# A change to a kernel

A Trainium2 kernel in raw Bass for eight cores. Each change is traced through the code before it is run; then its result is given, and at the end why.

## The inputs

The reference program's inputs, by name, type and shape, before any split over the cores:

~~~text
L0_attn_a_x: float32 [16, 1024, 256]
L0_attn_a_Wq: float32 [256, 128]
L0_attn_a_bq: float32 [128]
L0_attn_a_Wk: float32 [256, 128]
L0_attn_a_bk: float32 [128]
L0_attn_a_Wv: float32 [256, 128]
L0_attn_a_bv: float32 [128]
L0_attn_a_Wg: float32 [256, 128]
L0_attn_a_bg: float32 [128]
L0_attn_a_Wo: float32 [128, 256]
L0_attn_a_bo: float32 [256]
L0_attn_a_gamma: float32 [256]
L0_attn_a_beta: float32 [256]
L0_attn_b_conv_w: float32 [256, 1, 4]
L0_attn_b_conv_b: float32 [256]
L0_attn_b_Win: float32 [256, 80]
L0_attn_b_b_in: float32 [80]
L0_attn_b_Wout: float32 [16, 256]
L0_attn_b_b_out: float32 [256]
L0_attn_b_A_log: float32 [16]
L0_ffn_w_gate: float32 [704, 256]
L0_ffn_w_up: float32 [704, 256]
L0_ffn_w_down: float32 [256, 704]
~~~

## The kernel

This version passes the check below. Parts that the changes do not touch are left out, as marked.

~~~python
from contextlib import ExitStack
import concourse.bass as bass
from concourse import mybir
F32 = mybir.dt.float32
F16 = mybir.dt.float16
BF16 = mybir.dt.bfloat16
I32 = mybir.dt.int32
ALU = mybir.AluOpType
ACT = mybir.ActivationFunctionType
AX_X = mybir.AxisListType.X
P = 128
CORES = 8
# ... lines 13 to 21 left out
def live(n, count):
    return 0 <= n < count
# ... lines 24 to 27 left out
def broadcast(ap, shape):
    return ap.to_broadcast(list(shape))
class WeightQuantizer:
    GATE, UP, DOWN = range(3)
    def __init__(self, nc, ctx, ident, ident16, w_gate, w_up, w_down, gateT, upT, downT, downT_low, units, floors,
                 peak_bank, turn_banks):
        def sb(name, shape, dtype=F32):
            return ctx.enter_context(nc.sbuf_tensor(f"w_{name}", shape, dtype))
        def sem(name):
            return ctx.enter_context(nc.semaphore(f"w_{name}"))
        self.nc, self.ident, self.ident16 = nc, ident, ident16
        self.w_gate, self.w_up, self.w_down = w_gate, w_up, w_down
        self.gateT, self.upT, self.downT, self.downT_low = gateT, upT, downT, downT_low
        self.units, self.floors = units, floors
        self.inter, self.hidden = w_gate.shape
# ... lines 43 to 45 left out
        self.starts = [sum(t * k for t, k in self.jobs[:j]) for j in range(3)]
        total = sum(t * k for t, k in self.jobs)
# ... lines 48 to 57 left out
        self.loaded = [sem(f"loaded{j}") for j in range(3)]
        self.scaled, self.peaked, self.inverse_ready = sem("scaled"), sem("peaked"), sem("inverse_ready")
        self.peaks_turned, self.peak_ready, self.unit_spread, self.lift_ready = (
            sem("peaks_turned"), sem("peak_ready"), sem("unit_spread"), sem("lift_ready"))
        self.t_ready, self.magic_ready, self.rounded, self.quantized = (
            sem("t_ready"), sem("magic_ready"), sem("rounded"), sem("quantized"))
        self.turned, self.high_ready, self.low_ready = sem("turned"), sem("high_ready"), sem("low_ready")
        self.rounds = self.turn_rounds()
        self.last = len(self.rounds) - 1
# ... lines 67 to 85 left out
    def scales_on_vector(self, dve):
# ... lines 87 to 101 left out
        for column, part, first, end in ((self.GATE, slice(0, half), 0, middle + per_tile), (self.GATE, slice(half, P), 0, middle),
                                         (self.UP, slice(0, half), middle + per_tile, up_end), (self.UP, slice(half, P), middle, up_end),
                                         (self.DOWN, slice(0, P), up_end, self.scale.shape[1])):
            nc.vector.tensor_reduce(self.peaks[part, column:column + 1], self.scale[part, first:end], AX_X,
# ... lines 106 to 117 left out
    def powers_on_tensor(self, pe):
        pe.wait_ge(self.peak_ready, 2)
        self.nc.tensor.matmul(self.unit_ps, broadcast(self.peak_bits[:].bitcast(F32), [3, P]), self.ident[0:3, 0:3],
                              start=True, stop=True).then_inc(self.unit_spread, 1)
    LIFTED = 12
    def lifts_on_vector(self, dve):
# ... lines 124 to 141 left out
        nc.vector.tensor_scalar(self.floors[:, XB:XB + IB], broadcast(products[:, 1:2], [P, IB]), H_LIFT * SCALE_FLOOR, None,
                                ALU.mult).then_inc(ready, 1)
    def multiply_on_pool(self, pool, j):
# ... lines 145 to 149 left out
        self.nc.gpsimd.tensor_tensor(self.t[:, j % 2, 0:t * k].rearrange("p (b e) -> p b e", e=QBLOCK),
                                     self.rows(j).rearrange("p (b e) -> p b e", e=QBLOCK),
                                     broadcast(self.blocks(self.inverse, j).unsqueeze(2), [P, blocks, QBLOCK]),
# ... lines 153 to 159 left out
    def round_on_vector(self, dve, j, part):
# ... lines 161 to 173 left out
        for i in range(tiles):
            dest = self.rows(j)[:, i * k:(i + 1) * k] if j < 2 else self.down[:, i, 0:k]
            last = nc.vector.scalar_tensor_tensor(
                dest.rearrange("p (b e) -> p b e", e=QBLOCK),
                tt[:, i * k:(i + 1) * k].rearrange("p (b e) -> p b e", e=QBLOCK), -(1.0 - NUDGE),
                broadcast(self.blocks(self.scale, j)[:, i * per_row:(i + 1) * per_row].unsqueeze(2), [P, per_row, QBLOCK]),
# ... lines 180 to 185 left out
    def turn_rounds(self):
# ... lines 187 to 189 left out
        for first, count in chunks_of(len(row_tiles), 4):
            for c in range(self.hidden // P):
                turns = [(self.rows(j)[:, m * self.hidden + c * P:m * self.hidden + (c + 1) * P], slice(i * P, (i + 1) * P))
                         for i, (j, m) in enumerate(row_tiles[first:first + count])]
                leaves = []
                for weight, dest, lo, hi in ((self.GATE, self.gateT, 0, edge), (self.UP, self.upT, edge, 2 * edge)):
                    begin, end = max(lo, first * P), min(hi, (first + count) * P)
                    if begin < end:
                        parts = [dest[:, o, c, begin - lo:end - lo] for o in range(2)]
                        leaves.append((weight, slice(begin - first * P, end - first * P), *parts))
                rounds.append((turns, max(j for j, _ in row_tiles[first:first + count]) + 1, leaves))
        D = self.hidden
        for first, count in chunks_of(self.downT.shape[1], 2):
            turns = []
            for c in range(first, first + count):
                at = (c - first) * D
# ... lines 206 to 208 left out
            rounds.append((turns, 3, [(self.DOWN, slice(0, count * D), self.downT[:, first:first + count],
                                       self.downT_low[:, first:first + count])]))
        return rounds
    def highs_through(self, r):
        return sum(len(leaves) for _, _, leaves in self.rounds[:r + 1])
    def lows_through(self, r):
        return self.highs_through(r)
    def bank(self, r):
        return self.turn_banks[:, r % self.turn_banks.shape[1]]
    def shaped(self, ap, like):
        return ap if len(like.shape) == 2 else ap.rearrange("p (a b) -> p a b", b=like.shape[2])
    def turn_on_tensor(self, pe, r):
        turns, jobs, _ = self.rounds[r]
        pe.wait_ge(self.quantized, jobs)
        before = r - self.turn_banks.shape[1]
# ... lines 224 to 228 left out
        last.then_inc(self.turned, 1)
    def high_on_scalar(self, act, r):
        act.wait_ge(self.turned, r + 1)
        act.wait_ge(self.lift_ready, self.LIFTED)
        for weight, cols, high, _ in self.rounds[r][2]:
            self.nc.scalar.activation(high, self.shaped(self.bank(r)[:, cols], high), ACT.Identity,
                                      scale=self.lift[:, weight:weight + 1]).then_inc(self.high_ready, 1)
    def low_on_vector(self, dve, r):
        leaves = self.rounds[r][2]
        dve.wait_ge(self.high_ready, self.highs_through(r))
        for weight, cols, high, low in leaves:
            self.nc.vector.scalar_tensor_tensor(low, self.shaped(self.bank(r)[:, cols], high), self.lift[:, weight:weight + 1], high,
                                                ALU.mult, ALU.subtract).then_inc(self.low_ready, 1)
def gated_attention(nc, ctx, banks, ident, level_masks, load_constants, load_state_space, later_loads, quantizer_of, x_in, x_res, Wq, bq, Wk, bk, Wv, bv, Wg, bg, Wo, bo, gamma, beta):
    batches, seq, D = x_in.shape
    S = Wq.shape[1]
# ... lines 245 to 248 left out
    DC = D // P
# ... lines 250 to 255 left out
    def sb(name, shape):
        return ctx.enter_context(nc.sbuf_tensor(name, shape, F32))
    def sem(name):
        return ctx.enter_context(nc.semaphore(name))
    w_qkg = sb("w_qkg", [P, 3, DC, S])
    w_v = sb("w_v", [P, DC, S])
# ... lines 262 to 277 left out
    normT = sb("normT", [P, DC, G])
# ... lines 279 to 294 left out
    constants_in, weights_in, biases_in, output_in, later_in = (
        sem("constants_in"), sem("a_weights_in"), sem("a_biases_in"), sem("a_output_in"), sem("later_in"))
    x_loaded = [sem(f"x_loaded{i}") for i in range(2)]
    constants = sem("a_constants")
    bn_ready, x_stats, x_rstd_ready, norm_ready = sem("bn_ready"), sem("x_stats"), sem("x_rstd_ready"), sem("norm_ready")
    x_eps_ready, y_eps_ready = sem("x_eps_ready"), sem("y_eps_ready")
    x_shift_ready = sem("x_shift_ready")
    normT_done, normT_ready = sem("normT_done"), sem("normT_ready")
    q_done, k_done, g_done, v_done = sem("q_done"), sem("k_done"), sem("g_done"), sem("v_done")
    q_ready, k_ready, g_ready, v_ready = sem("q_ready"), sem("k_ready"), sem("g_ready"), sem("v_ready")
    level_done, decay_ready = sem("level_done"), sem("decay_ready")
    masked_ready, diagonal_ready = sem("masked_ready"), sem("diagonal_ready")
    off_ready, scores_ready = sem("off_ready"), sem("scores_ready")
    keys_done, keys_ready, update_done, state_ready = sem("keys_done"), sem("keys_ready"), sem("update_done"), sem("state_ready")
    out_done, outT_ready, y_done, y_ready = sem("out_done"), sem("outT_ready"), sem("y_done"), sem("y_ready")
    ybn_ready, y_stats, y_rstd_ready, z_ready = sem("ybn_ready"), sem("y_stats"), sem("y_rstd_ready"), sem("z_ready")
    y_shift_ready, scaled_ready = sem("y_shift_ready"), sem("scaled_ready")
    beta_ready, bo_ready, x1_ready = sem("beta_ready"), sem("bo_ready"), sem("x1_ready")
# ... lines 313 to 358 left out
    def gpsimd(pool):
# ... lines 360 to 364 left out
        def step(k, p, parts=ALL):
            if k == 0:
                pool.wait_ge(biases_in, BIASES)
            if live(k, groups):
                pool.wait_ge(norm_ready, k + 1)
                xk = x_res[:, bass.ds(k * T, T), :]
                nc.gpsimd.tensor_tensor(xk, xk, broadcast(beta_all[:].unsqueeze(1), [P, T, D]),
# ... lines 372 to 374 left out
                nc.gpsimd.tensor_tensor(residual[:, p], norm[:], broadcast(bo_all[:].unsqueeze(1), [P, T, D]),
                                        ALU.add).then_inc(bo_ready, 1)
            if 1 in parts and live(k - 2, groups):
# ... lines 378 to 387 left out
            if live(k + 1, groups):
# ... lines 389 to 399 left out
            if 2 in parts and live(k - 2, groups):
# ... lines 401 to 403 left out
                nc.gpsimd.tensor_tensor(y[:], y[:], broadcast(gamma_all[:].unsqueeze(1), [P, T, D]),
# ... lines 405 to 408 left out
    def tensor(pe):
# ... lines 410 to 454 left out
        def project(which, bank, c, done):
            last = nc.tensor.matmul(proj_ps[:, bank, :], w_qkg[:, which, c], normT[:, c],
                                    start=c == 0, stop=c == DC - 1)
            if c == DC - 1:
                last.then_inc(done, 1)
        def v_product(tiles, n, final):
            for t in tiles:
                for c in range(DC):
                    last = nc.tensor.matmul(proj_ps[:, 2, t * S:(t + 1) * S], normT[:, c, t * P:(t + 1) * P],
                                            w_v[:, c], start=c == 0, stop=c == DC - 1)
# ... lines 465 to 473 left out
        def step(k, p, parts=ALL):
            a, b = live(k, groups), live(k - 1, groups)
# ... lines 476 to 485 left out
            if 0 in parts and live(k - 2, groups):
                y_product(k - 2)
            for i in range(2, 8):
                if a and i in (3, 4):
                    transposes(k, p, i - 3)
                for half in range(HALVES):
# ... lines 492 to 495 left out
                    if a and i == 4:
                        pe.wait_ge(normT_ready, DC * k + half + 1)
# ... lines 498 to 527 left out
            if b:
                pe.wait_ge(scores_ready, n + 1)
                for c in range(T):
                    first = r == 0 and c == 0
                    out = out_ps[:, c * P:(c + 1) * P]
                    last = nc.tensor.matmul(out, v[:, r, c], scoresT[:, c], start=True, stop=first)
                    if not first:
# ... lines 535 to 539 left out
    def scalar(act):
# ... lines 541 to 545 left out
        def step(k, p, parts=ALL):
            if 0 in parts and live(k - 2, groups):
# ... lines 548 to 551 left out
            if live(k, groups):
                act.wait_ge(x_shift_ready, k + 1)
                act.wait_ge(x_loaded[p], 8 * (k - p) + 16)
                if k >= 1:
                    act.wait_ge(normT_done, DC * k)
# ... lines 557 to 563 left out
                for c in range(DC):
                    act.wait_ge(normT_done, DC * k + c + 1)
# ... lines 566 to 578 left out
            if 2 in parts and live(k - 2, groups):
# ... lines 580 to 585 left out
            if live(k, groups):
                act.wait_ge(g_done, k + 1)
                nc.scalar.activation(g[:, p], proj_ps[:, 1], ACT.Sigmoid, bias=b_qkg[:, 2:3]).then_inc(g_ready, 1)
            if live(k - 1, groups):
# ... lines 590 to 606 left out
    def vector(dve):
        def decay(n, p, i, half):
# ... lines 609 to 627 left out
            nc.vector.tensor_tensor(both, both, broadcast(gates.rearrange("p b h -> p h b").unsqueeze(3), [P, 2, nb, m]),
# ... lines 629 to 631 left out
        def step(k, p, parts=ALL):
            b, c = live(k - 1, groups), 1 in parts and live(k - 2, groups)
            ahead = live(k + 1, groups)
# ... lines 635 to 648 left out
            if 0 in parts and live(k - 3, groups):
# ... lines 650 to 662 left out
            if c:
                dve.wait_ge(y_ready, k - 1)
                for t in range(T):
                    last = nc.vector.bn_stats(ybn[:, t], y[:, t])
# ... lines 667 to 672 left out
            if c:
                for t in range(T):
                    last = nc.vector.bn_aggr(y_mv[:, t], ybn[:, t])
# ... lines 676 to 682 left out
            def statistics(tiles):
                if ahead:
                    for t in tiles:
                        nc.vector.bn_stats(bn[:, t], tile(k + 1, t)).then_inc(bn_ready, 1)
# ... lines 687 to 695 left out
            if ahead:
                for t in range(T):
                    last = nc.vector.bn_aggr(x_mv[:, 1 - p, t], bn[:, t])
# ... lines 699 to 709 left out
            if b:
# ... lines 711 to 713 left out
                nc.vector.tensor_tensor(
                    masked[:], small_ps[:, 0:SMALL * T * BASE].rearrange("p (l t e) -> p l t e", l=SMALL, t=T),
                    broadcast(level_masks[:].unsqueeze(2), [P, SMALL, T, BASE]), ALU.mult).then_inc(masked_ready, 1)
# ... lines 717 to 725 left out
            if live(k, groups):
# ... lines 727 to 729 left out
                nc.vector.tensor_tensor(v[:, p], proj_ps[:, 2].rearrange("p (t s) -> p t s", s=S),
                                        broadcast(bv_all[:].unsqueeze(1), [P, T, S]), ALU.add).then_inc(v_ready, 1)
# ... lines 732 to 754 left out
class StateSpaceWeights:
    KINDS = 3
    def __init__(self, nc, ctx, conv_w, Win, A_log, Wout):
        def sb(what, shape):
            return ctx.enter_context(nc.sbuf_tensor(f"s_{what}", shape, F32))
        D, self.taps = conv_w.shape[0], conv_w.shape[2]
        self.N = A_log.shape[0]
        self.DC = D // P
        self.E = (Win.shape[1] - self.N) // 2 // self.N
        self.rows = (self.KINDS - 1) * QUADRANT + self.N
        assert self.E == 2
        self.w_in, self.w_mean = sb("w_in", [P, self.DC, Win.shape[1]]), sb("w_mean", [P, self.DC, self.rows])
        self.tap, self.conv_b = sb("tap", [P, self.DC, self.taps]), sb("conv_b", [P, self.DC])
# ... lines 768 to 770 left out
        self.loads = 6 + self.DC + self.E
    def load(self, sp, loaded, conv_w, conv_b, Win, b_in, Wout, b_out, A_log):
        N, E = self.N, self.E
        sp.dma_start(self.w_in[:], Win.rearrange("(c p) n -> p c n", p=P)).then_inc(loaded, 16)
        sp.dma_start(self.tap[:], conv_w.rearrange("(c p) o k -> p c (o k)", p=P)).then_inc(loaded, 16)
        for c in range(self.DC):
# ... lines 777 to 783 left out
def feed_forwards_and_state_space(nc, ctx, banks, before, ident, ident16, x_res, gateT, upT, downT, downT_low, units, floors, ssm, seq, out_view):
    tiles, D = x_res.shape[1], x_res.shape[2]
    inter = gateT.shape[3]
    DC = D // P
    half = inter // 2
    XB, HB = D // QBLOCK, inter // QBLOCK
    B = HB + XB
    W = inter + D
# ... lines 792 to 794 left out
    BANK = banks.shape[2]
    edge = inter - BANK
    H_BEHIND, Y_BEHIND = 3, 6
# ... lines 798 to 801 left out
    LEFT = (TAPS - 1) // 2
# ... lines 803 to 817 left out
    PAIRS = per_half // 2
    PAIR_STEP = [step + 1 + i for step in SCAN_STEP for i in range(PAIRS)]
    def sb(what, shape, dtype=F32):
        return ctx.enter_context(nc.sbuf_tensor(f"f_{what}", shape, dtype))
    def sem(what):
        return ctx.enter_context(nc.semaphore(f"f_{what}"))
# ... lines 824 to 828 left out
    on_grid = sb("on_grid", [P, W], F16)
    scale, inverse = sb("scale", [P, 2, B]), sb("inverse", [P, B])
    high, low = sb("high", [P, 2, B, 2], BF16), sb("low", [P, 2, B, 2], F16)
    CHUNKS = -(-W // P)
    parts = sb("parts", [P, 2, 2, CHUNKS * P], F16)
    turned = (sb("turned", [P, 2 * CHUNKS, P], F16),
              before.quantizer.magic[:, 0:CHUNKS * P].bitcast(F16).rearrange("p (c t) -> p c t", t=P))
# ... lines 836 to 839 left out
    s_T_ps = banks[:, 5, 0:DC * P].rearrange("p (c t) -> p c t", t=P)
    s_bn, s_mv, s_rstd = sb("s_bn", [P, 6]), sb("s_mv", [P, 2, 2]), sb("s_rstd", [P, 2])
# ... lines 842 to 844 left out
    s_normT = sb("s_normT", [P, sequences, DC, LEFT + seq + RIGHT])
    s_conv = sb("s_conv", [P, 2, DC, HALF])
    s_tap = before.quantizer.t[:].rearrange("p j k -> p (j k)")[:, 0:(TAPS - 2) * DC * HALF].rearrange(
        "p (t c l) -> p t c l", t=TAPS - 2, c=DC)
    delta, soft, decay, taylor, b_bar = (before.quantizer.w[0:N, i * HALF:(i + 1) * HALF] for i in range(5))
    state = before.quantizer.w[0:N, 5 * HALF:7 * HALF].rearrange("n (h l) -> n h l", h=2)
    gated = sb("gated", [N + 1, HALF])
    a, flat, a_neg, a_inv, a_flat, not_flat = (sb(w, [N, 1]) for w in ("a", "flat", "a_neg", "a_inv", "a_flat", "not_flat"))
    taylor_1, taylor_2 = sb("taylor_1", [N, 1]), sb("taylor_2", [N, 1])
    s_ps, pair_ps = banks[0:rows, 3], banks[:, 4].rearrange("p (t d) -> p t d", t=2)
    sum_ready, mean_ready, squares_ready, var_ready, root_ready, shift_ready, norm_ready = (
        sem("sum_ready"), sem("mean_ready"), sem("squares_ready"), sem("var_ready"), sem("root_ready"),
        sem("shift_ready"), sem("norm_ready"))
    peaks, scale_ready, inverse_ready = sem("peaks"), sem("scale_ready"), sem("inverse_ready")
# ... lines 859 to 865 stand in the diff
    s_cleared, s_w_step, s_w_ready, s_a_ready, s_a_step = (
        sem("s_cleared"), sem("s_w_step"), sem("s_w_ready"), sem("s_a_ready"), sem("s_a_step"))
    s_bn_ready, s_stats, s_eps_ready, s_rstd_ready, s_shift_ready, s_norm_ready = (
        sem("s_bn_ready"), sem("s_stats"), sem("s_eps_ready"), sem("s_rstd_ready"), sem("s_shift_ready"), sem("s_norm_ready"))
    s_T_done, s_normT_ready, tap_ready, conv_step = (
        sem("s_T_done"), sem("s_normT_ready"), sem("tap_ready"), sem("conv_step"))
    projected, evacuated, exp_ready, log_ready, soft_ready, decay_ready, taylor_ready = (
        sem("projected"), sem("evacuated"), sem("exp_ready"), sem("log_ready"), sem("soft_ready"),
        sem("decay_ready"), sem("taylor_ready"))
    scan_step, gated_ready, pair_done, pair_added = (
        sem("scan_step"), sem("gated_ready"), sem("pair_done"), sem("pair_added"))
    span = (-3, turns + Y_BEHIND - 1)
    CLEARED = 8
    W_STEPS, A_STEPS = 5, 10
    FOLDS = TAPS - 2 + DC
    SCAN_STEPS = 4
    def live(n):
        return 0 <= n < tiles or tiles + GAP <= n < turns
    def through(n):
        return max(0, min(n + 1, tiles)) + max(0, min(n + 1, turns) - tiles - GAP)
    def slot_live(k):
# ... lines 887 to 894 stand in the diff
    def tile_of(n):
        return n if n < tiles else n - tiles - GAP
    def x_tile(i):
        return x_res[:, i, :]
    def tile(n):
        return x_tile(tile_of(n))
    def slot_blocks(slot):
        return slice(0 if live(slot) else XB, B if live(slot - H_BEHIND) else XB)
    def slot_cols(slot):
        return slice(0 if live(slot) else D, W if live(slot - H_BEHIND) else D)
    def by_block(ap):
        return ap.rearrange("p (b e) -> p b e", e=QBLOCK)
    def by_pair(ap):
        return ap.rearrange("p (b f e) -> p b f e", f=QBLOCK // 2, e=2)
    def head_tile(k, behind):
        i = k - Y_BEHIND - behind
        return i if 0 <= i < tiles else None
    def heads_before(k):
        return max(0, min(k - Y_BEHIND - 1, tiles))
    def planned(steps, k):
        return [(u, tap) for u, plan in enumerate(steps) for tap, step in enumerate(plan) if step == k]
    def half_cols(u):
# ... lines 917 to 928 stand in the diff
        sp.wait_ge(s_cleared, CLEARED)
        stores = tiles // STORE
        for k in range(turns + H_BEHIND):
            turn(k)
            for j in range(stores):
                if k == tiles + GAP + j * STORE + STORE - 1 + Y_BEHIND:
                    store(j)
        for j in range(stores):
            if tiles + GAP + j * STORE + STORE - 1 + Y_BEHIND >= turns + H_BEHIND:
                store(j)
        sp.wait_ge(stored, 16 * stores)
    def gpsimd(pool):
# ... lines 941 to 946 left out
        nc.gpsimd.memset(parts[:], 0.0).then_inc(s_cleared, 1)
        nc.gpsimd.memset(ssm.w_mean[:], 0.0).then_inc(s_cleared, 1)
        pool.wait_ge(s_cleared, CLEARED)
        def feed_forward(k):
            p = k % 2
            if slot_live(k):
                blocks, t = slot_blocks(k), by_block(t_all[:, p, slot_cols(k)])
                count = blocks.stop - blocks.start
                pool.wait_ge(inverse_ready, slots_through(k))
                nc.gpsimd.tensor_tensor(t, t, broadcast(inverse[:, blocks].unsqueeze(2), [P, count, QBLOCK]),
                                        ALU.mult).then_inc(t_ready, 1)
                pool.wait_ge(high_ready, slots_through(k))
                nc.gpsimd.tensor_tensor(low[:, p, blocks], broadcast(scale[:, p, blocks].unsqueeze(2), [P, count, 2]),
                                        high[:, p, blocks], ALU.subtract).then_inc(split_ready, 1)
            n = k + 2
            if live(n):
                pool.wait_ge(var_ready, through(n))
                here = slice(p, p + 1)
                nc.gpsimd.tensor_tensor(root[:, here], root[:, here], minus_half, ALU.pow).then_inc(root_ready, 1)
                pool.wait_ge(root_ready, through(n))
                wait_some(pool, norm_ready, through(n - 2))
                nc.gpsimd.tensor_tensor(rstd[:, here], root[:, here], s_minus_one[:], ALU.mult)
                nc.gpsimd.tensor_tensor(shift[:, here], mean[:, here], root[:, here], ALU.mult).then_inc(shift_ready, 1)
        def convolve(k):
            for u, tap in planned(SUM_STEP, k):
                tap += 1
                h, cols = u % 2, half_cols(u)
                pool.wait_ge(tap_ready, DC * ((TAPS - 1) * u + tap + 1))
                wait_some(pool, conv_step, FOLDS * u + tap - 1)
# ... lines 976 to 982 stand in the diff
                r, shift_of_s = s_rstd[:, i % 2:i % 2 + 1], s_shift[:, i % 2:i % 2 + 1]
                nc.gpsimd.tensor_tensor(r, s_mv[:, i % 2, 1:2], s_eps[:], ALU.add).then_inc(s_eps_ready, 1)
                nc.gpsimd.tensor_tensor(shift_of_s, s_mv[:, i % 2, 0:1], s_minus_one[:], ALU.mult).then_inc(s_eps_ready, 1)
                pool.wait_ge(s_eps_ready, 2 * i + 2)
                nc.gpsimd.tensor_tensor(r, r, minus_half, ALU.pow).then_inc(s_rstd_ready, 1)
                pool.wait_ge(s_rstd_ready, i + 1)
                nc.gpsimd.tensor_tensor(shift_of_s, shift_of_s, r, ALU.mult).then_inc(s_shift_ready, 1)
        def state_space_series(k):
            if k in SCAN_STEP:
# ... lines 992 to 1006 left out
    def tensor(pe):
        def project(n, w, out, first, end):
            x_hi, x_lo = 0, CHUNKS
            passes = ([(x_hi + c, 0, c) for c in range(DC)] + [(x_lo + c, 0, c) for c in range(DC)]
                      + [(x_hi + c, 1, c) for c in range(DC)])
            for j, (c, side, wc) in enumerate(passes):
                last = nc.tensor.matmul(out[:, first:end], turned[n % 2][:, c], w[:, side, wc, first:end],
                                        start=j == 0, stop=j == len(passes) - 1)
            return last
        def feed_forward(k):
            x, h = k - 2, k - 5
            if x == 0:
                pe.wait_ge(before.masked_ready, before.groups)
                pe.wait_ge(before.off_ready, before.groups)
# ... lines 1021 to 1037 stand in the diff
                passes = ([(hT[:, side + c], downT[:, c]) for side in (hi, lo) for c in range(whole)]
                          + [(hT[0:rest, side + whole], downT[0:rest, whole]) for side in (hi, lo)]
                          + [(hT[:, hi + c], downT_low[:, c]) for c in range(whole)]
                          + [(hT[0:rest, hi + whole], downT_low[0:rest, whole])])
                for j, (part, w) in enumerate(passes):
                    last = nc.tensor.matmul(y_ps, part, w, start=j == 0, stop=j == len(passes) - 1)
                last.then_inc(y_done, 1)
            state_space_project(k)
        def state_space_pair(k):
            if k in PAIR_STEP:
# ... lines 1048 to 1050 left out
                for t in range(2):
                    first = ((j % PAIRS) * 2 + t) * P
                    last = nc.tensor.matmul(pair_ps[:, t], gated[:, first:first + P], ssm.w_out[:],
                                            start=True, stop=True)
                last.then_inc(pair_done, 1)
        def state_space_transpose(k):
            i = head_tile(k, 1)
            if i is not None:
                pe.wait_ge(s_norm_ready, i + 1)
                wait_some(pe, s_normT_ready, i)
                for c in range(DC):
                    last = nc.tensor.transpose(s_T_ps[:, c], s_norm[:, i % 2, c * P:(c + 1) * P], ident[:])
                last.then_inc(s_T_done, 1)
        def state_space_project(k):
            if k in PROJECT_STEP:
# ... lines 1066 to 1071 left out
                for c in range(DC):
                    last = nc.tensor.matmul(s_ps, ssm.w_mean[:, c], s_conv[:, u % 2, c],
                                            start=c == 0, stop=c == DC - 1)
                last.then_inc(projected, 1)
        def step(k):
            feed_forward(k)
        return step
    def scalar(act):
        def feed_forward(k):
            p = k % 2
            if slot_live(k - 1):
                act.wait_ge(t_ready, slots_through(k - 1))
                wait_some(act, rounded, slots_through(k - 2))
# ... lines 1085 to 1091 stand in the diff
            if live(n):
                act.wait_ge(sum_ready, through(n))
                nc.scalar.activation(mean[:, p:p + 1], row_sum[:, p:p + 1], ACT.Identity,
                                     scale=1.0 / D).then_inc(mean_ready, 1)
            state_space_decays(k)
            n = k - 2
            if live(n):
                act.wait_ge(gate_done, through(n))
                wait_some(act, h_ready, through(n - 2))
                nc.scalar.activation(silu[:, p], gate_ps, ACT.Silu, scale=units[:, 0:1]).then_inc(silu_ready, 1)
            n = k + 2
            if live(n):
                act.wait_ge(mean_ready, through(n))
                wait_some(act, var_ready, through(n - 2))
                wait_some(act, squares_ready, through(n - 1))
# ... lines 1107 to 1109 left out
            if live(n):
                act.wait_ge(shift_ready, through(n))
                wait_some(act, summed, slots_through(k - 1))
# ... lines 1113 to 1117 left out
            if slot_live(k):
                act.wait_ge(scale_ready, slots_through(k))
                wait_some(act, parts_ready, slots_through(k - 2))
                s = slot_blocks(k)
                nc.scalar.activation(high[:, p, s], broadcast(scale[:, p, s].unsqueeze(2), [P, s.stop - s.start, 2]),
                                     ACT.Identity).then_inc(high_ready, 1)
            n = k + 2
            if live(n):
                act.wait_ge(squares_ready, through(n))
                nc.scalar.activation(root[:, p:p + 1], squares[:, p:p + 1], ACT.Identity, bias=eps,
                                     scale=X_LIFT ** -2 / D).then_inc(var_ready, 1)
        def row_sums(n):
            if live(n):
                if n < tiles:
                    act.wait_ge(before.x1_ready, n // before.group_tiles + 1)
                else:
                    act.wait_ge(pair_added, tile_of(n) // 2 + 1)
                wait_some(act, mean_ready, through(n - 2))
                wait_some(act, sum_ready, through(n - 1))
# ... lines 1137 to 1143 stand in the diff
                nc.scalar.activation(s_norm[:, i % 2], x_tile(i), ACT.Identity, scale=s_rstd[:, i % 2:i % 2 + 1],
                                     bias=s_shift[:, i % 2:i % 2 + 1]).then_inc(s_norm_ready, 1)
        def state_space_projections(k):
            if k in LOG_STEP:
                u = LOG_STEP.index(k)
                act.wait_ge(projected, u + 1)
                wait_some(act, soft_ready, u)
                wait_some(act, taylor_ready, 2 * u)
                nc.scalar.activation(delta, s_ps[DELTA], ACT.Identity, bias=ssm.b_mean[:, 0:1]).then_inc(evacuated, 1)
# ... lines 1153 to 1171 left out
                    act.wait_ge(s_normT_ready, last_tile[u] + 1)
                    wait_some(act, projected, u - 1)
                else:
                    wait_some(act, conv_step, FOLDS * u)
                multiply_tap(u, tap)
        def multiply_tap(u, tap):
            s, h, cols = u // 2, u % 2, half_cols(u)
            for c in range(DC):
                product = s_tap[:, tap - 1, c] if tap else s_conv[:, h, c]
# ... lines 1181 to 1187 stand in the diff
                    act.wait_ge(s_cleared, CLEARED)
                act.wait_ge(s_T_done, i + 1)
                s, first = i // per_seq, LEFT + (i % per_seq) * P
                nc.scalar.activation(s_normT[:, s, :, first:first + P], s_T_ps, ACT.Identity).then_inc(s_normT_ready, 1)
        def step(k):
            if k == span[0]:
# ... lines 1194 to 1200 stand in the diff
        def weights():
            dve.wait_ge(before.later_in, before.later_loads)
            dve.wait_ge(s_cleared, CLEARED)
            nc.vector.tensor_copy(ssm.w_mean[:, :, DELTA], ssm.w_in[:, :, 0:N]).then_inc(s_w_step, 1)
            for kind, kind_rows in ((1, B_ROWS), (2, C_ROWS)):
                first = N + (kind - 1) * N * ssm.E
                pairs = ssm.w_in[:, :, first:first + N * ssm.E].rearrange("p c (n e) -> p c n e", e=ssm.E)
                nc.vector.scalar_tensor_tensor(ssm.w_mean[:, :, kind_rows], pairs[:, :, :, 0], 1.0, pairs[:, :, :, 1],
                                               ALU.mult, ALU.add).then_inc(s_w_step, 1)
# ... lines 1210 to 1231 left out
        def feed_forward(k):
            p, r = k % 2, 1 - k % 2
            t, before = t_all[:, p], t_all[:, r]
            now, late = slot_live(k), slot_live(k - 1)
            h = k - H_BEHIND
            cols, s = slot_cols(k), slot_blocks(k)
            past, past_s = slot_cols(k - 1), slot_blocks(k - 1)
            if live(h):
                dve.wait_ge(silu_ready, through(h))
                dve.wait_ge(up_done, through(h))
                wait_some(dve, summed, slots_through(k - 2))
                nc.vector.scalar_tensor_tensor(t[:, D:W], up_ps, units[:, 1:2], silu[:, r],
                                               ALU.mult, ALU.mult).then_inc(h_ready, 1)
            if now:
                if live(k):
                    dve.wait_ge(norm_ready, through(k))
                if live(h):
                    dve.wait_ge(h_ready, through(h))
                wait_some(dve, split_ready, slots_through(k - 2))
# ... lines 1251 to 1253 left out
            if live(n):
                dve.wait_ge(y_done, through(n))
                nc.vector.scalar_tensor_tensor(tile(n), y_ps, units[:, 2:3], tile(n),
                                               ALU.mult, ALU.add).then_inc(y_added, 1)
            if k in SCAN_STEP:
                u = SCAN_STEP.index(k)
                dve.wait_ge(log_ready, u + 1)
                nc.vector.scalar_tensor_tensor(soft, delta, 0.0, soft, ALU.max, ALU.add).then_inc(soft_ready, 1)
            if now:
# ... lines 1263 to 1273 stand in the diff
                pair = x_res[:, 2 * j:2 * j + 2, :]
                nc.vector.tensor_tensor(pair, pair, pair_ps, ALU.add).then_inc(pair_added, 1)
            if late:
                dve.wait_ge(summed, slots_through(k - 1))
# ... lines 1278 to 1307 stand in the diff
                s, h, cols = u // 2, u % 2, half_cols(u)
                dve.wait_ge(conv_step, FOLDS * u + TAPS - 2)
                for c in range(DC):
                    sums = s_conv[:, h, c, 0:cols]
                    nc.vector.scalar_tensor_tensor(sums, s_normT[:, s, c, h * HALF + TAPS - 1:h * HALF + TAPS - 1 + cols],
                                                   ssm.tap[:, c, TAPS - 1:TAPS], sums, ALU.mult, ALU.add).then_inc(conv_step, 1)
        def state_space(k):
            last_tap(k)
            if k in SCAN_STEP:
                u = SCAN_STEP.index(k)
                done = SCAN_STEPS * u
                dve.wait_ge(decay_ready, u + 1)
                nc.vector.tensor_scalar(b_bar, decay, 1.0, a_inv[:], ALU.subtract, ALU.mult).then_inc(scan_step, 1)
                dve.wait_ge(scan_step, done + 1)
                dve.wait_ge(taylor_ready, 2 * u + 2)
                nc.vector.scalar_tensor_tensor(b_bar, b_bar, flat[:], taylor, ALU.add, ALU.add).then_inc(scan_step, 1)
                dve.wait_ge(scan_step, done + 2)
                nc.vector.scalar_tensor_tensor(b_bar, s_ps[B_ROWS], ssm.b_mean[:, 1:2], b_bar,
                                               ALU.add, ALU.mult).then_inc(scan_step, 1)
                dve.wait_ge(scan_step, done + 3)
                before = state[:, 0, HALF - 1:HALF] if u % 2 else 0.0
                nc.vector.tensor_tensor_scan(state[:, u % 2], decay, b_bar, before, ALU.mult, ALU.add).then_inc(scan_step, 1)
                dve.wait_ge(scan_step, done + 4)
                wait_some(dve, pair_done, PAIRS * u)
                nc.vector.scalar_tensor_tensor(gated[0:N], s_ps[C_ROWS], ssm.b_mean[:, 2:3], state[:, u % 2],
                                               ALU.add, ALU.mult).then_inc(gated_ready, 1)
        def step(k):
# ... lines 1335 to 1339 left out
            state_space(k)
        return step
    return Programs(span, sync, gpsimd, tensor, scalar, vector)
def hybrid_block(nc, inputs, level_masks_in, ident_in, out):
    x = inputs["L0_attn_a_x"]
    batches, seq, D = x.shape
    tiles = batches * seq // P
    inter = inputs["L0_ffn_w_gate"].shape[0]
    out_view = out.rearrange("b (h t p) d -> (b h) p t d", t=2, p=P)
    with ExitStack() as ctx:
# ... lines 1350 to 1352 left out
        gateT = ctx.enter_context(nc.sbuf_tensor("gateT", [P, 2, D // P, inter], F16))
        upT = ctx.enter_context(nc.sbuf_tensor("upT", [P, 2, D // P, inter], F16))
        downT = ctx.enter_context(nc.sbuf_tensor("downT", [P, -(-inter // P), D], F16))
        downT_low = ctx.enter_context(nc.sbuf_tensor("downT_low", [P, -(-inter // P), D], F16))
        units = ctx.enter_context(nc.sbuf_tensor("units", [P, 5], F32))
        floors = ctx.enter_context(nc.sbuf_tensor("floors", [P, (inter + D) // QBLOCK], F32))
        level_masks = ctx.enter_context(nc.sbuf_tensor("level_masks_sb", list(level_masks_in.shape), F32))
# ... lines 1360 to 1362 left out
        parts = (gateT, upT, downT, downT_low, units, floors)
        def quantizer_of(inner, peak_bank, turn_banks):
            return WeightQuantizer(nc, inner, ident, ident16, inputs["L0_ffn_w_gate"], inputs["L0_ffn_w_up"],
                                   inputs["L0_ffn_w_down"], *parts, peak_bank, turn_banks)
# ... lines 1367 to 1375 left out
        layers = feed_forwards_and_state_space(nc, ctx, banks, attention, ident, ident16, x_res, *parts, ssm, seq, out_view)
        (first, last), (fill, drain) = attention.span, layers.span
        BEFORE = (1, 4, 5, 6, 7)
        late = [(last - 2, attention.ALL), *((last - 1, (part,)) for part in attention.ALL), (last, attention.ALL)]
        turns = [("attention", k, attention.ALL) for k in range(first, last - 2)]
# ... lines 1381 to 1383 left out
        def run(attend, forward):
            for layer, k, parts in turns:
                if layer == "attention":
                    attend(k, k % 2, parts)
# ... lines 1388 to 1413 left out
def kernel(**inputs):
# ... lines 1415 to 1423 left out
    per_core = x.shape[0] // CORES
    for name in inputs:
        shape = (per_core,) + x.shape[1:] if name == x_name else arrays[name].shape
        args[name] = nc.dram_tensor(name, shape, F32, kind="ExternalInput").ap()
    arrays["level_masks"], arrays["identity"] = level_mask_table(), np.eye(P, dtype=np.float32)
    consts = [nc.dram_tensor(n, arrays[n].shape, F32, kind="ExternalInput").ap() for n in ("level_masks", "identity")]
    out = nc.dram_tensor("out", args[x_name].shape, F32, kind="ExternalOutput").ap()
# ... lines 1431 to 1434 left out
~~~

## The check

Each version is built for the chip and then run in the instruction-level simulator with its race detector on. The run must end, and the outputs must be finite and agree with the reference within bounds. A version can fail by a data race, a semaphore race, a deadlock, NaN or inf, wrong values, a read of memory that it has not written, or a refusal by the build. The simulator fills memory that was never written with NaN and refuses most reads of bytes that still belong to an earlier tile.

## Change 1, to the kernel above

~~~diff
--- before.py
+++ after.py
@@ -859,7 +859,8 @@
     high_ready, split_ready = sem("high_ready"), sem("split_ready")
     t_ready, magic_ready, summed, rounded, parts_ready = (
         sem("t_ready"), sem("magic_ready"), sem("summed"), sem("rounded"), sem("parts_ready"))
-    turned_in = [sem(f"turned_in{i}") for i in range(2)]
+    x_turned, h_turned = [sem(f"x_turned{i}") for i in range(2)], [sem(f"h_turned{i}") for i in range(2)]
+    highs_ready = sem("highs_ready")
     gate_done, up_done, silu_ready, h_ready = sem("gate_done"), sem("up_done"), sem("silu_ready"), sem("h_ready")
     y_done, y_added = sem("y_done"), sem("y_added")
     stored = sem("stored")
@@ -887,8 +888,10 @@
         return live(k) or live(k - H_BEHIND)
     def slots_through(k):
         return sum(slot_live(i) for i in range(k + 1))
-    def turns_through(k):
-        return 16 * sum(slot_live(i) for i in range(k % 2, k + 1, 2))
+    def x_turns(k):
+        return 2 * 16 * sum(live(i) for i in range(k % 2, k + 1, 2))
+    def h_turns(k):
+        return 2 * 16 * sum(live(i - H_BEHIND) for i in range(k % 2, k + 1, 2))
     def wait_some(eng, semaphore, count):
         if count > 0:
             eng.wait_ge(semaphore, count)
@@ -917,12 +920,22 @@
         return HALF - (u % 2)
     def sync(sp):
         def turn(k):
-            if slot_live(k):
+            p = k % 2
+            def transpose(side, first, last):
+                return sp.dma_start_transpose(turned[p][:, side * CHUNKS + first:side * CHUNKS + last],
+                                              parts[:, p, side, first * P:last * P])
+            x, h = live(k), live(k - H_BEHIND)
+            if x:
+                wait_some(sp, up_done, through(k - 2))
+                sp.wait_ge(highs_ready, slots_through(k))
+                transpose(0, 0, DC).then_inc(x_turned[p], 16)
                 sp.wait_ge(parts_ready, slots_through(k))
-                wait_some(sp, up_done, through(k - 2))
+                transpose(1, 0, DC).then_inc(x_turned[p], 16)
+            if h:
                 wait_some(sp, y_done, through(k - 2 - H_BEHIND))
-                sp.dma_start_transpose(turned[k % 2][:], parts[:, k % 2].rearrange("p o i -> p (o i)")
-                                       ).then_inc(turned_in[k % 2], 16)
+                sp.wait_ge(parts_ready, slots_through(k))
+                for side in range(2):
+                    transpose(side, DC, CHUNKS).then_inc(h_turned[p], 16)
         def store(j):
             sp.wait_ge(y_added, tiles + j * STORE + STORE)
             sp.dma_start(out_view[j], x_res[:, j * STORE:(j + 1) * STORE, :]).then_inc(stored, 16)
@@ -976,7 +989,7 @@
                 sums = s_conv[:, h, :, 0:cols]
                 nc.gpsimd.tensor_tensor(sums, sums, s_tap[:, tap - 1, :, 0:cols], ALU.add).then_inc(conv_step, 1)
         def state_space_head(k):
-            i = head_tile(k, 1)
+            i = head_tile(k, 0)
             if i is not None:
                 pool.wait_ge(s_stats, i + 1)
                 wait_some(pool, s_norm_ready, i - 1)
@@ -1021,17 +1034,19 @@
                 pe.wait_ge(before.quantizer.high_ready, before.quantizer.highs_through(before.quantizer.last))
                 pe.wait_ge(before.quantizer.low_ready, before.quantizer.lows_through(before.quantizer.last))
             state_space_pair(k)
-            if slot_live(x):
-                pe.wait_ge(turned_in[x % 2], turns_through(x))
             if live(x):
+                pe.wait_ge(x_turned[x % 2], x_turns(x))
                 wait_some(pe, silu_ready, through(x - 1))
                 project(x, gateT, gate_ps, 0, BANK)
                 wait_some(pe, h_ready, through(x - 1))
+                state_space_transpose(k)
                 project(x, gateT, gate_ps, BANK, inter)
                 project(x, upT, up_ps, 0, edge).then_inc(gate_done, 1)
+            else:
+                state_space_transpose(k)
                 project(x, upT, up_ps, edge, inter).then_inc(up_done, 1)
-            state_space_transpose(k)
             if live(h):
+                pe.wait_ge(h_turned[x % 2], h_turns(x))
                 wait_some(pe, y_added, through(h - 1))
                 hT = turned[x % 2]
                 hi, lo = DC, CHUNKS + DC
@@ -1085,7 +1100,7 @@
                 cols = slot_cols(k - 1)
                 nc.scalar.activation(magic[:, cols], t_all[:, 1 - p, cols], ACT.Abs, scale=MAGIC).then_inc(magic_ready, 1)
             state_space_projections(k)
-            state_space_normalize(k)
+            state_space_evict(k)
             if k + 3 < tiles:
                 row_sums(k + 3)
             n = k + 2
@@ -1137,7 +1152,7 @@
                 nc.scalar.activation(unused[:, 0], tile(n), ACT.Identity,
                                      accum_out=row_sum[:, n % 2:n % 2 + 1]).then_inc(sum_ready, 1)
         def state_space_normalize(k):
-            i = head_tile(k, 1)
+            i = head_tile(k, 0)
             if i is not None:
                 act.wait_ge(s_shift_ready, i + 1)
                 wait_some(act, s_T_done, i - 1)
@@ -1181,7 +1196,7 @@
                 nc.scalar.activation(product[:, 0:cols], s_normT[:, s, c, h * HALF + tap:h * HALF + tap + cols], ACT.Identity,
                                      scale=ssm.tap[:, c, tap:tap + 1],
                                      bias=0.0 if tap else ssm.conv_b[:, c:c + 1]).then_inc(tap_ready, 1)
-        def state_space(k):
+        def state_space_evict(k):
             i = head_tile(k, 1)
             if i is not None:
                 if i == 0:
@@ -1194,7 +1209,7 @@
                 act.wait_ge(before.later_in, before.later_loads)
                 nc.scalar.activation(a[:], ssm.a_log[:], ACT.Exp).then_inc(s_a_ready, 1)
             feed_forward(k)
-            state_space(k)
+            state_space_normalize(k)
             multiply_taps(k)
         return step
     def vector(dve):
@@ -1263,11 +1278,21 @@
                 dve.wait_ge(peaks, slots_through(k))
                 nc.vector.scalar_tensor_tensor(scale[:, p, s], scale[:, p, s], (1.0 + NUDGE) / 6.0, floors[:, s], ALU.mult,
                                                ALU.max).then_inc(scale_ready, 1)
+            i = head_tile(k, 0)
+            if i is not None:
+                dve.wait_ge(y_added, i + 1)
+                wait_some(dve, s_stats, i)
+                nc.vector.bn_stats(s_bn[:], x_tile(i)).then_inc(s_bn_ready, 1)
             if late:
                 dve.wait_ge(magic_ready, slots_through(k - 1))
                 wait_some(dve, rounded, slots_through(k - 2))
                 nc.vector.scalar_tensor_tensor(total[:, past], magic[:, past], MAGIC, before[:, past],
                                                ALU.max, ALU.add).then_inc(summed, 1)
+            if i is not None:
+                dve.wait_ge(s_bn_ready, i + 1)
+                wait_some(dve, s_rstd_ready, i - 1)
+                wait_some(dve, s_norm_ready, i - 1)
+                nc.vector.bn_aggr(s_mv[:, i % 2], s_bn[:]).then_inc(s_stats, 1)
             if k in PAIR_STEP:
                 j = PAIR_STEP.index(k)
                 dve.wait_ge(pair_done, j + 1)
@@ -1278,30 +1303,20 @@
                 wait_some(dve, parts_ready, slots_through(k - 2))
                 nc.vector.scalar_tensor_tensor(on_grid[:, past], magic[:, past], MAGIC, total[:, past], ALU.max,
                                                ALU.subtract).then_inc(rounded, 1)
-            i = head_tile(k, 0)
-            if i is not None:
-                dve.wait_ge(y_added, i + 1)
-                wait_some(dve, s_stats, i)
-                nc.vector.bn_stats(s_bn[:], x_tile(i)).then_inc(s_bn_ready, 1)
             if late:
                 dve.wait_ge(rounded, slots_through(k - 1))
                 dve.wait_ge(split_ready, slots_through(k - 1))
-                if k >= 3 and slot_live(k - 3):
-                    dve.wait_ge(turned_in[r], turns_through(k - 3))
+                if k >= 3:
+                    wait_some(dve, x_turned[r], x_turns(k - 3))
+                    wait_some(dve, h_turned[r], h_turns(k - 3))
                 shape = [P, past_s.stop - past_s.start, QBLOCK // 2, 2]
-                for side, factor in ((0, high), (1, low)):
-                    last = nc.vector.tensor_tensor(by_pair(parts[:, r, side, past]), by_pair(on_grid[:, past]),
-                                                   broadcast(factor[:, r, past_s].unsqueeze(2), shape), ALU.mult)
-                last.then_inc(parts_ready, 1)
+                for side, factor, done in ((0, high, highs_ready), (1, low, parts_ready)):
+                    nc.vector.tensor_tensor(by_pair(parts[:, r, side, past]), by_pair(on_grid[:, past]),
+                                            broadcast(factor[:, r, past_s].unsqueeze(2), shape), ALU.mult).then_inc(done, 1)
             if now:
                 dve.wait_ge(scale_ready, slots_through(k))
                 wait_some(dve, t_ready, slots_through(k - 1))
                 nc.vector.reciprocal(inverse[:, s], scale[:, p, s]).then_inc(inverse_ready, 1)
-            if i is not None:
-                dve.wait_ge(s_bn_ready, i + 1)
-                wait_some(dve, s_rstd_ready, i - 1)
-                wait_some(dve, s_norm_ready, i - 1)
-                nc.vector.bn_aggr(s_mv[:, i % 2], s_bn[:]).then_inc(s_stats, 1)
         def last_tap(k):
             if k in PROJECT_STEP:
                 u = PROJECT_STEP.index(k)
~~~

### Trace

1. Hunks in diff order.
 - Semaphores: `turned_in[2]` becomes `x_turned[2]`, `h_turned[2]` and `highs_ready`.
 - Counters: `turns_through` becomes `x_turns` and `h_turns`, each 2·16 per live slot.
 - `sync.turn`: one DMA transpose becomes up to four, x chunks 0..DC and h chunks DC..CHUNKS, for two sides.
 - Pool `state_space_head`: `head_tile(k, 1)` becomes `head_tile(k, 0)`.
 - PE `feed_forward`: split waits; `state_space_transpose(k)` moves between the projections; an `else:` is added before the last `up_ps` projection.
 - ACT: evict moves early, normalize moves late with `head_tile(k, 0)`.
 - DVE: bn_stats and bn_aggr move earlier; `parts` sides increment `highs_ready` and `parts_ready` separately; waits on `x_turned` and `h_turned`.

2. Counters. Slot 0 (x only): two transposes of 16 give `x_turned[0]` = 32, and `x_turns(0)` = 32. Slot 2: 64 both ways. Slot 3 is the first with h: `h_turns(3)` = 32·(live(-2)+live(0)) = 32, from two h transposes on p=1. The full increments are waited for, and every earlier DMA on that semaphore is included in the total. This closes.

3. Is the side and chunk layout consistent? `parts[:, p, side, first*P:last*P]` goes to `turned[p][:, side*CHUNKS+first : side*CHUNKS+last]`. PE reads `x_lo = CHUNKS`, `hi, lo = DC, CHUNKS + DC`. These match the old flattened order, side by side.

4. Are high-side reads of `parts` ordered? DVE increments `highs_ready` on side 0 and `parts_ready` on side 1, once each per late slot. SP waits `highs_ready` before x side 0 and `parts_ready` before the rest. `highs_ready` reaches `slots_through(k)` exactly at slot k. ACT's reuse of `high` still waits `parts_ready`, the later increment. All transposes are issued from SP, so there is one transposing stream.

5. DVE reuse of `parts[:, r]`: slot k-1 follows slot k-3 of the same parity. At k=3, `x_turns(0)` = 32 and `h_turns(0)` = 0, which `wait_some` skips. At k=6, r=1, `h_turns(3)` = 32. The wait now covers both families, so the removed `turned_in` wait is replaced.

6. DVE head: bn_stats of tile i waits `y_added` ≥ i+1. For k=6, i=0, n=0 is added earlier in the same step (the `y_done` block stands before it). bn_aggr waits `s_bn_ready`. Pool at k=6 waits `s_stats` ≥ 1, ACT normalizes at the end of k=6, PE transposes at k=7 with `head_tile(k, 1)`, and ACT evicts at k=7 under `s_T_done`. The single `s_bn` is guarded by `s_stats`, i. The order is consistent.

7. PE block, as it stands after the change:
 `if live(x): ... project(x, gateT, gate_ps, BANK, inter)`; `project(x, upT, up_ps, 0, edge).then_inc(gate_done, 1)`; `else: state_space_transpose(k)`; `project(x, upT, up_ps, edge, inter).then_inc(up_done, 1)`.
 The last line keeps 16 spaces of indentation, so it belongs to the `else`. Does the `up_done` projection still run for live tiles? It does not. It runs only for dead x.

8. First trips. `span` starts at -3 and x = k-2.
 - k=-3: x=-5, dead. PE runs `project(-5, upT, up_ps, edge, inter)` on `turned[1]`, the quantizer's `magic` viewed as F16.
 - k=-2: x=-4, `turned[0]`, a fresh SBUF tensor whose only printed writers are SP's transposes, first for slot 0.
 - k=-1, 0, 1: x=-3, -2, -1, again buffers 1, 0, 1.
 - k=2: x=0, live; no `up_done` projection.

9. What orders these five projections? The waits that protect them stand under `if x == 0:`: `before.masked_ready`, `before.off_ready`, `quantizer.high_ready`, `quantizer.low_ready`. None has been reached at k=-3..1. So PE reads `upT` with no printed wait for the last ACT high and DVE low writes. Earlier PE waits for turn-bank reuse may order some `upT` rounds; those lines (224–228) are left out, as is the bank of `up_ps`.

10. `turned` on its own. SP at slot 0 does `wait_some(sp, up_done, through(-2))` with count 0, so nothing, then waits `highs_ready` ≥ 1 and writes `turned[0]`. PE at k=0 reads `turned[0]` with no `x_turned` wait, since that wait is inside `if live(x)`. No printed line orders that read against the transpose, in either direction. At k=1 the same pair exists for `turned[1]`: slot 1 also has `through(-1)` = 0. An accidental chain through attention would have to pass from these PE steps to DVE's slot 0 or 1; no semaphore of the projections does so, as `up_done` ≥ 1 is first awaited for k=2 on SP and h=0 on DVE.

11. The same reads meet unwritten bytes: at k=-2 slot 0 cannot normally have been transposed, so `turned[0]` holds NaN. That is a second early symptom, at nearly the same moment.

12. Middle trips. `up_done` has 5 from the prologue. DVE at h=0..4 passes `up_done` ≥ 1..5 on stale `up_ps[:, edge:inter]`, so values are wrong. At h=5 it needs 6, and the next increment comes only when x is dead again, at x=tiles. PE at x needs `h_ready` ≥ `through(x-1)`; at x=7 that is 7, and DVE is stuck at 5. With more than seven tiles, PE never reaches x=tiles, so the program hangs. The tile count is `batches * seq // P`, 16 here. This comes later than steps 9 to 11.

13. Weighing. The misplaced `else` breaks the version. The earliest consequences are prologue matmuls with no waits: unordered against the transpose into `turned`. A NaN-filled `turned[0]` follows at once, and a hang comes further on if the run were allowed to continue. The race detector is expected to stop the run first on an unordered access; the NaN or unwritten read and the hang are the alternatives.

Verdict before the run: it fails with a data race (chance of passing: 2 in 100).

### Result

The version read memory that it had not written, or went out of bounds.

~~~text
RuntimeError: Attempt to read data for sbuf tensor upT (id: 10) accessed memory that's uninitialized
~~~

## Trying a fix

Step 7 found the fault, and step 8 its first trip. The message's `upT` is the weight operand that the misplaced `up_done` projection reads at k=-3, before the quantizer has filled it; id 10 is that tensor's number. The projection belongs in the live branch.

~~~diff
--- before.py
+++ after.py
@@ -1043,7 +1043,7 @@
                 project(x, gateT, gate_ps, BANK, inter)
                 project(x, upT, up_ps, 0, edge).then_inc(gate_done, 1)
+                project(x, upT, up_ps, edge, inter).then_inc(up_done, 1)
             else:
                 state_space_transpose(k)
-                project(x, upT, up_ps, edge, inter).then_inc(up_done, 1)
             if live(h):
                 pe.wait_ge(h_turned[x % 2], h_turns(x))
~~~

Every live tile again gets one `up_done`, after the x transposes and the quantizer waits, and a dead x only transposes the state-space tile. The earlier PE transpose needs `s_norm_ready` from ACT's previous step, so no cycle appears. The split DMA counts close. What remains is a second fault hidden by the early stop, in the left-out lines or in the split transposes, which had no chance to run. Chance of passing: 88 in 100.

The patched version passed the check.

The pass confirms the cause; the patched version was not run on a chip. The patch cures the fault and gives up no part of the change: the split transposes, `highs_ready` and the earlier `state_space_transpose(k)` stay, though no run tested them one by one. The cause's "at k=-3" is likely but not shown, since the message names no step and the order of the attention steps is partly left out. No other printed place needs the mend.

## Why change 1 failed

The rule that decides the case is the check's own: a version fails by a read of memory that it has not written. Before the change, the `up_done` projection stood under `if live(x):`, behind the `quantizer.high_ready` and `low_ready` waits of `if x == 0:`, which cover the last writes of the weights.

A chip would be harmed too (not run), by the code alone: live tiles never get this projection, so DVE uses stale columns of `up_ps`, and with more than six tiles the program stalls.

The trace in hindsight. Step 13 ranked wrongly. Step 9 had it that "PE reads `upT` with no printed wait", but step 13 expected the race detector to stop the run first and kept an unwritten read only as an alternative. It did not ask whether `upT` holds anything on the prologue trips, which precede the `x == 0` waits; a read of unwritten bytes was the plain first suspect. Step 11 did raise unwritten memory, but only for `turned[0]` at k = -2, one trip after the first projection that takes `upT`.

The counts in step 12 hold, but it does not name PE's first stop, and its bound on the tiles is one too loose. `up_done` ends the prologue at 5, so DVE stops at h = 5, where it needs 6. PE then stops at x = 6, because `wait_some(pe, h_ready, through(x - 1))` asks for `through(5)` = 6, not at x = 7. More than six tiles are therefore enough for the stall. The step also omits SP, which with more than seven tiles asks for `up_done` of 6 at slot 7.

The hang and the unordered `turned` reads of step 10 are absent from the patched version.

To carry over. When an `else:` is inserted above a line that was in the `if` body, list the trips on which that line now runs, and check whether its operands are written before the first of them. If nothing can have written them by then, forecast the unwritten read ahead of the race.
